# A change to a kernel

A Trainium2 kernel in Tile. Each change is traced through the code before it is run; then its result is given, and at the end why.

## The inputs

The reference program's inputs, by name, type and shape:

~~~text
x: float32 [32, 64, 1024]
itok_B_0_15: int32 [32]
itok_B_3_7: int32 [32]
L0_cond_weights: float32 [16, 64, 64]
L0_ffn_weight: float32 [1024, 1024]
L0_ffn_lora_A: float32 [8, 1024, 16]
L0_ffn_lora_B: float32 [8, 16, 1024]
L0_ffn_gw1: float32 [32, 1024]
L0_ffn_gb1: float32 [32]
L0_ffn_ln_gamma: float32 [32]
L0_ffn_ln_beta: float32 [32]
L0_ffn_gw2: float32 [8, 32]
L0_ffn_gb2: float32 [8]
L1_cond_weight: float32 [8, 1024, 1024]
L1_ffn_w_gate: float32 [2752, 1024]
L1_ffn_w_up: float32 [2752, 1024]
L1_ffn_w_down: float32 [1024, 2752]
~~~

## The kernel

This version passes the check below. Parts that the changes do not touch are left out, as marked.

~~~python
from contextlib import ExitStack
import numpy as np
import concourse.bass as bass
import concourse.tile as tile
from concourse import mybir
from concourse.bass import ds
from concourse._compat import with_exitstack
F32 = mybir.dt.float32
F16 = mybir.dt.float16
F8 = mybir.dt.float8e4
I32 = mybir.dt.int32
AF = mybir.ActivationFunctionType
ALU = mybir.AluOpType
AX = mybir.AxisListType
PSUM = bass.MemoryType.PSUM
DRAM = bass.MemoryType.DRAM
B, S, D = 32, 64, 1024
N = B * S
P = 128
KB = D // P
TB = 512
NTB = N // TB
# ... lines 23 to 25 left out
NL = 8
SLOTS = 17
E0, EN = 3, 5
I = 2752
NBLK = I // P
NJ = NBLK // 2
EPS = 1e-5
XS = 64.0
WS = 1024.0
DS = 1.0 / WS
# ... lines 36 to 58 left out
):
    nc = tc.nc
    V, A, G, T, SY = nc.vector, nc.scalar, nc.gpsimd, nc.tensor, nc.sync
    const = ctx.enter_context(tc.tile_pool(name="const", bufs=1))
    big = ctx.enter_context(tc.tile_pool(name="big", bufs=8))
    stp = ctx.enter_context(tc.tile_pool(name="stp", bufs=4))
    dram = ctx.enter_context(tc.tile_pool(name="dram", bufs=1, space=DRAM))
    x1d = dram.tile([KB // 2, NTB, P, 2, TB], F32, name="x1d")
    y1d = [dram.tile([SLOTS * P + N, w], F16, name=f"y1d{i}") for i, w in enumerate((1024, 512, 512))]
    y1e = dram.tile([SLOTS * P + TB, 512], F16, name="y1e")
# ... lines 69 to 72 left out
    sle_i = const.tile([1, 2, SLOTS], I32, name="sle_i")
    wru_i = const.tile([1, B], I32, name="wru_i")
    pru_i = const.tile([1, B], I32, name="pru_i")
    rare_i = const.tile([1, 1], I32, name="rare_i")
    ones32 = const.tile([P, P], F32, name="ones32")
    V.memset(ones32, 1.0)
    NACC = 44
    acc = const.tile([P, 3, NACC], F32, name="acc")
    V.memset(acc, 0.0)
    thr = const.tile([P, 8], F32, name="thr")
    wmp = ExitStack()
# ... lines 84 to 86 left out
    def split(hi, lo, src, scale, hi_eng=None, lo_eng=None):
        A.activation(hi, src, AF.Copy, scale=scale)
        (lo_eng or V).scalar_tensor_tensor(lo, src, scale, hi, ALU.mult, ALU.subtract)
    pvals = {}
    def pos_val(eng, b):
        if (eng, b) not in pvals:
            src, top = (pru_i, SLOTS * P + b * S) if eng is SY else (pos_i, min(b * P + S, SLOTS * P - S))
# ... lines 94 to 96 left out
    psB = ctx.enter_context(tc.tile_pool(name="psB", bufs=8, space=PSUM))
    l0 = ExitStack()
# ... lines 99 to 105 left out
    tabf = stp.tile([P, 16, S], F32, tag="st", name="tabf")
# ... lines 107 to 129 left out
    def router(t0, nt):
# ... lines 131 to 150 left out
        A.activation(var, var, AF.Sqrt, bias=epst, scale=1.0 / GH)
# ... lines 152 to 176 left out
        def top(src, o):
# ... lines 178 to 198 left out
        tb = q // 4
        y = y0[tb]
        cols = slice((q % 4) * P, (q % 4) * P + P)
        pg = psB.tile([P, 2, 160], F32, tag="ps", name=f"pg{q}")
# ... lines 203 to 208 left out
    def slot_table():
# ... lines 210 to 223 left out
        eq, m1, m2 = t("eq"), t("m1"), t("m2")
# ... lines 225 to 233 left out
        for _ in range(4):
            yield
        rkp = psB.tile([P, B], F32, tag="ps", name="rkp")[0:B]
# ... lines 237 to 269 left out
        for _ in range(4):
            yield
        sp = psB.tile([P, 2 * B + SLOTS], F32, tag="ps", name="sp")
        sep, sop, sfp = sp[0:B, 0:B], sp[0:B, B : 2 * B], sp[0:B, 2 * B :]
        for d, v in ((sep, m1), (sop, m3), (sfp, m4)):
            T.matmul(d, ones32[0:B, 0:B], v, start=True, stop=True)
            yield
        r = slice(0, 1)
        pf, so, rare, mx, sf = (t(nm, n)[r] for nm, n in (("pf", B), ("so", B), ("rare", 1), ("mx", 1), ("sf", SLOTS)))
        V.tensor_tensor(so, sop[r], half[r, 0:B], ALU.mult)
        yield
        V.tensor_tensor(pf, sep[r], ev[r, 0:B], ALU.mult)
# ... lines 282 to 284 left out
        V.scalar_tensor_tensor(pf, pf, 2.0, half[r, 0:B], ALU.mult, ALU.add)
        yield
        V.tensor_scalar(pf, pf, float(S), float(SLOTS * P - S), ALU.mult, ALU.min)
# ... lines 288 to 290 left out
        V.tensor_reduce(rare, ev[r, 0:B], AX.X, ALU.add)
        yield
        V.tensor_scalar(rare, rare, float(SLOTS), None, ALU.is_gt)
        yield
        V.tensor_scalar(so, idr[r], float(E0), None, ALU.is_lt)
        yield
        V.tensor_reduce(mx, so, AX.X, ALU.max)
# ... lines 298 to 300 left out
        V.tensor_copy(rare_i, rare)
        yield
        V.tensor_tensor(so, bat, pf, ALU.subtract)
        yield
        V.scalar_tensor_tensor(pf, so, rare, pf, ALU.mult, ALU.add)
        yield
        V.tensor_copy(pru_i, pf)
        yield
        V.tensor_scalar(wru_i, idr[r], 256.0, None, ALU.mult)
        yield
        V.tensor_scalar(sf, sfp[r], 256.0, -256.0 * E0, ALU.mult, ALU.add)
        yield
        V.tensor_scalar(sle_i[:, 0, :], sf, 0.0, None, ALU.max)
# ... lines 314 to 344 stand in the diff
            T.transpose(pt[:, t, :], tmp[:, tb * 4 + t, 0:128], eyes)
        sl_ = slice(tb * TB, tb * TB + TB)
        pf_ = pt.rearrange("p a b -> p (a b)")
        split(tws[:, 0, sl_], tws[:, 1, sl_], pf_, 1.0)
    wpool = wmp.enter_context(tc.tile_pool(name="wpool", bufs=2, side="right"))
    xtp = wmp.enter_context(tc.tile_pool(name="xtp", bufs=2, side="right"))
    wm = {}
    def load_wm(op):
        wm[op] = wpool.tile([P, 2, KB, 256], F16, tag="wm", name=f"wm{op}")
        for k in (0, 4):
            wf = stp.tile([P, 4, 256], F32, tag="st", name=f"wf{op}_{k}")
            SY.dma_start(wf, wmain[op, :, k : k + 4])
            yield
            split(wm[op][:, 0, k : k + 4], wm[op][:, 1, k : k + 4], wf, WS)
            yield
    def main_steps(op, o, tb):
        ps = psB.tile([P, TB], F32, tag="ps", name=f"ps{op}_{o}_{tb}")
        oc = slice(o * P, o * P + P)
        first = True
        for wh, yh in ((0, 0), (1, 0), (0, 1)):
            for k in range(KB):
                T.matmul(ps, wm[op][:, wh, k, oc], y0[tb][yh][:, k, :], start=first, stop=False)
                first = False
                yield ps
    def main_mm(op, o, tb):
        for ps in main_steps(op, o, tb):
            pass
        return ps
    def lora_mm(ps, op, o, tb):
        oc = slice(op * 256 + o * P, op * 256 + o * P + P)
        tk = slice(tb * TB, tb * TB + TB)
# ... lines 376 to 391 stand in the diff
                eng.tensor_copy(xsl[op][:, :, :, ds(pv, S)], hl[:, :, :, j * S : j * S + S])
    bb = nc.cur_bb.bb.instructions
    seen = [len(bb)]
    last_of = {}
    def strict():
        for ins in bb[seen[0] :]:
            e = ins.engine
            if e in (T.engine, V.engine, A.engine, G.engine, SY.engine):
                if e in last_of:
                    tc.add_manual_dep(
                        ins,
                        last_of[e],
                        mybir.DependencyInfo(mybir.DependencyClass.NoSync, mybir.DependencyReason.DATA),
                        reason="strict",
# ... lines 406 to 411 stand in the diff
                tc.add_manual_dep(
                    ins,
                    last_of[ins.engine],
                    mybir.DependencyInfo(mybir.DependencyClass.NoSync, mybir.DependencyReason.DATA),
                    reason="behind",
                )
    NQ = B // 2
    xf, xh, routers, tables = {}, {}, [], []
    POOL_LO = (8, 10, 12, 14)
    def fetch(q):
        if q < NQ:
            xf[q] = l0s.tile([P, D], F32, tag="xf", name=f"xf{q}", bufs=4)
            SY.dma_start(xf[q], x[q])
    def slack():
        for gen in (routers, tables, routers):
            if gen:
                run(gen[0])
    def split_x(q):
        if q >= NQ:
            return
        h = xh[q] = l0s.tile([P, 2, D], F16, tag="xh", name=f"xh{q}")
        A.activation(h[:, 0, :], xf[q], AF.Copy, scale=XS)
        if q in POOL_LO:
            G.tensor_tensor(xf[q], xf[q], c64.to_broadcast([P, D]), ALU.mult)
            G.tensor_tensor(h[:, 1, :], xf[q], h[:, 0, :], ALU.subtract)
        else:
            V.scalar_tensor_tensor(h[:, 1, :], xf[q], XS, h[:, 0, :], ALU.mult, ALU.subtract)
    def mix(q):
        tb = q // 4
        if q % 4 == 0:
            y0[tb] = [big.tile([P, KB, TB], F16, tag="big", name=f"y0_{tb}_{i}") for i in range(2)]
        y, h = y0[tb], xh[q]
        cols = slice((q % 4) * P, (q % 4) * P + P)
        for g in range(2):
            pc = psB.tile([P, 4, P], F32, tag="ps", name=f"pc{q}_{g}")
            for t in range(4):
                tt = slice((g * 4 + t) * P, (g * 4 + t) * P + P)
                T.matmul(pc[:, t, :], h[:, 0, tt], blk[:, q, 0, :], start=True, stop=False)
                T.matmul(pc[:, t, :], h[:, 0, tt], blk[:, q, 1, :], start=False, stop=False)
                T.matmul(pc[:, t, :], h[:, 1, tt], blk[:, q, 0, :], start=False, stop=True)
            split(y[0][:, g * 4 : g * 4 + 4, cols], y[1][:, g * 4 : g * 4 + 4, cols], pc, DS)
# ... lines 453 to 459 stand in the diff
    def ahead_steps():
        for u in order[:LA]:
            for n, ps in enumerate(main_steps(*u)):
                if n == 0:
                    ahead.append((ps, u))
                yield
    fill = ahead_steps()
    def run(gen, n=1):
        for _ in range(n):
            next(gen, None)
    A.activation(p1[:, 0:1], epst, AF.Sqrt)
    SY.dma_start(tabf, w0)
    SY.dma_start(crow, cond)
# ... lines 473 to 475 left out
    split(tab[:, :, 0, :], tab[:, :, 1, :], tabf, WS)
    for q in range(NQ):
        for h in range(2):
            b = 2 * q + h
            cv = G.value_load(crow[0:1, b : b + 1], min_val=0, max_val=15 * P)
            pr = slice(h * S, h * S + S)
            G.tensor_copy(
                blk[pr, q, :, h * S : h * S + S], tabw[pr, ds(cv, P)].rearrange("p (h d) -> p h d", h=2)
            )
    SY.dma_start(agf, ag)
# ... lines 486 to 488 left out
    split(ags[:, :, 0, :], ags[:, :, 1, :], agf, WS)
    SY.dma_start(gv, gvec.to_broadcast([P, gv.shape[1]]))
    wm0 = load_wm(0)
    ai = 0
    for q in range(NQ):
        fetch(q + 3)
        if q == 1:
            SY.dma_start(eyes, eye)
            run(wm0)
            tables.append(slot_table())
            run(tables[0])
        if q in (5, 9, 13):
            for r_ in routers:
                run(r_, 99)
            routers[:] = [router(q - 5, 4)]
        split_x(q + 2)
        slack()
        mix(q)
        if q >= 6:
            run(fill, 6)
        if q:
            down(q - 1)
# ... lines 511 to 517 stand in the diff
            lbf = stp.tile([P, D], F32, tag="st", name="lbf")
            SY.dma_start(lbf, lb)
        if q == 11:
            split(lbs[:, 0, :], lbs[:, 1, :], lbf, LBS)
    run(tables[0], 99)
    run(fill, 9)
    down(NQ - 1)
    run(routers[0], 99)
    lastr = router(NQ - 4, 4)
    run(lastr, 8)
    A.activation(p1[:, 0:1], epst, AF.Exp)
    run(lastr, 99)
    for _ in range(6):
        abs_step(ai)
        ai += 1
    run(fill, 58)
    cn = l0g.tile([P, 2, NE], F32, name="cn")
    V.tensor_reduce(cn[:, 0, :], oh1.rearrange("p t e -> p e t"), AX.X, ALU.add)
    V.tensor_reduce(cn[:, 1, :], oh2.rearrange("p t e -> p e t"), AX.X, ALU.add)
    cp = psB.tile([P, 2 * NE], F32, tag="ps", name="cp")
    T.matmul(cp, ones32, cn.rearrange("p k e -> p (k e)"), start=True, stop=True)
    A.activation(p2, p2, AF.Exp)
    V.tensor_scalar(p1, p2, 1.0, None, ALU.add)
    V.reciprocal(p1, p1)
    V.tensor_tensor(p2, p2, p1, ALU.mult)
    for _ in range(4):
        abs_step(ai)
        ai += 1
    run(fill, 10)
# ... lines 547 to 550 left out
    for o, p_, k in ((oh1, p1, 0), (oh2, p2, 1)):
        V.tensor_tensor(o, o, c3(p_), ALU.mult)
        V.tensor_tensor(o, o, b3(al[:, k, :]), ALU.mult)
    V.tensor_tensor(oh1, oh1, oh2, ALU.add)
    for tb in range(NTB):
        tv = tmp[:, tb * 4 : tb * 4 + 4, 0:128].rearrange("p t (e r) -> p t e r", r=R)
        V.tensor_tensor(
            tv, tv, oh1[:, tb * 4 : tb * 4 + 4, :].unsqueeze(3).to_broadcast([P, 4, NE, R]), ALU.mult
        )
    for tb in range(NTB):
        tw_block(tb)
        if tb == 0:
            run(fill, LA * 24)
# ... lines 564 to 635 stand in the diff
        return q
# ... lines 637 to 671 stand in the diff
        bound(qtail[:, h * 4 : h * 4 + 4], s_.bitcast(I32))
    yt = {}
    def load_y1(tb, part, js):
        k0, k1, src = ((0, 8, y1d[0]), None, (0, 4, y1d[1]), (4, 8, y1d[2] if tb else y1e))[part]
        key = (tb, part // 2)
        if key not in yt:
            yt[key] = (big if tb % 2 else big2).tile([P, KB, TB], F16, tag="big", name=f"yt{tb}_{part // 2}")
        for j in js:
            rv = pos_val(SY, tb * (TB // S) + j)
            SY.dma_start_transpose(yt[key][:, k0:k1, j * S : j * S + S], src[ds(rv, S), :])
    tt = {}
    def combos(tb, c):
        HT = TB // 2
        if c == 0:
            for c_ in range(2):
                tt[(tb, c_)] = big.tile([P, 2, 2, 4, HT], F16, tag="big", name=f"tt{tb}_{c_}")
        for k in range(2):
            z = big.tile([P, 8, HT], F32, tag="big", name=f"zy{tb}_{c}_{k}")
            for r in range(2):
                y = yt[(tb, r)]
                V.tensor_tensor(
                    z[:, 2 * r : 2 * r + 2].rearrange("p a b -> p (a b)"),
                    y[:, c * 4 + k, :], y[:, c * 4 + 2 + k, :], ALU.add,
                )
            V.tensor_tensor(z[:, 4:6], z[:, 1:4:2], z[:, 0:3:2], ALU.subtract)
            (V if tb == 0 else G).tensor_tensor(
                z[:, 6:8], z[:, 3:4].to_broadcast([P, 2, HT]), z[:, 1:5:3], ALU.subtract
            )
            V.tensor_tensor(z[:, 5], z[:, 4], z[:, 5], ALU.subtract)
            t = tt[(tb, c)]
            A.activation(t[:, k, 0], z[:, 4:8], AF.Copy)
            V.tensor_tensor(t[:, k, 1], z[:, 4:8], t[:, k, 0], ALU.subtract)
# ... lines 704 to 747 stand in the diff
                wf = wk[(c, k)].rearrange("p h e o -> p (h e o)")
                for j in range(gn):
                    s = g0 + j
                    xs = xsl[k // 2][:, :, k % 2, s * P : s * P + P]
                    for i, (xi, wi) in enumerate(((0, 0), (0, 1), (1, 0))):
                        T.matmul(
# ... lines 754 to 765 stand in the diff
            for yd_, c_ in ((yd, c0),) + (((y1e, 0),) if c == 3 and g0 < 8 else ()):
                G.dma_start(
# ... lines 768 to 787 stand in the diff
    xrp = ctx.enter_context(tc.tile_pool(name="xrp", bufs=2))
    ORDER = (1, 2, 5, 6, 7, 3, 4)
    PROD = {
        1: (A11, "B11"), 6: (S2, "T2"), 2: (A12, "B21"), 5: (S1, "T1"), 7: (S3, "T3"), 3: (S4, "B22"), 4: (A22, "T4"),
    }
    TI = {"T1": 0, "T4": 1, "T3": 2, "T2": 3}
    QI = {"B11": 0, "B21": 1, "B22": 2, "T1": 3, "T4": 4, "T3": 5, "T2": 6}
    qd, qpl = {}, {}
    for tb in range(NTB):
        def bsrc(which, kb, hl):
            c, k = kb // 2, kb % 2
            if which[0] == "T":
                return tt[(tb, c)][:, k, hl, TI[which], :]
            r, n = int(which[1]) - 1, int(which[2]) - 1
            return yt[(tb, r)][:, c * 4 + hl * 2 + k, n * HT : n * HT + HT]
# ... lines 803 to 813 stand in the diff
            nm = lambda j: f"qd{op}_{j}"
            qpl[op] = plp.tile([P, 4, P], F8, tag="qpl", name=f"qpl_{op}", bufs=3)
            for j in (A21, A11, A12, A22, S1, S2, S3, S4):
                q[j] = qdp.tile([P, NJ, P], F8, tag="qd", name=nm(j))
            qd[op] = q
            for n, d in ((0, q[A11]), (1, q[A12]), (3, q[A22]), (2, q[A21])):
                for h in range(2):
                    s_ = stp.tile([P, 5, P], F32, tag="st", name=f"ds{op}_{n}_{h}")
                    SY.dma_start(s_, wq[op, :, n * NJ + h * 5 : n * NJ + h * 5 + 5, :])
                    tc.keep_in_program_order(bound(d[:, h * 5 : h * 5 + 5], quotient(s_, 2)))
                    yield
            s_ = stp.tile([P, 4, P], F32, tag="st", name=f"ds{op}_p")
            SY.dma_start(s_, wq[op, :, 4 * NJ :, :])
            bound(qpl[op], quotient(s_, 2))
# ... lines 828 to 837 stand in the diff
            for j in (A11, A12, A22, S1, S2, S3, S4):
                tc.keep_in_program_order(SY.dma_start(qdd[op * 7 + j], qd[op][j].rearrange("p a b -> p (a b)")))
        def load_d(op):
            nm = lambda j: f"qe{tb}_{op}_{j}"
            qpl[op] = plp.tile([P, 4, P], F8, tag="qpl", name=f"qpe{tb}_{op}", bufs=3)
            SY.dma_start(qpl[op].rearrange("p a b -> p (a b)"), qpd[op])
            qd[op] = [None] * 7
            for j in (A11, A12, A22, S1, S2, S3, S4):
                qd[op][j] = qdp.tile([P, NJ, P], F8, tag="qd", name=nm(j))
                SY.dma_start(qd[op][j].rearrange("p a b -> p (a b)"), qdd[op * 7 + j])
        def quant_down():
# ... lines 849 to 854 left out
        groups = [(2 * j, 2 * j + 1) for j in range(NJ)] + [(NBLK - 1,)]
        ywork = [(p_, j) for p_ in (0, 2, 3) for j in range(TB // S)] if tb + 1 < NTB else []
# ... lines 857 to 859 left out
        for gi, g in enumerate(groups):
            if gi + 1 < len(groups):
                for i in groups[gi + 1]:
                    get_q(i)
            for p_, j in ywork[:3]:
                with tc.issue_after(sp_last[0].ins):
                    load_y1(tb + 1, p_, (j,))
            ywork = ywork[3:]
            nb = len(g)
            z = big.tile([P, 8, HT], F32, tag="big", name=f"z{tb}_{gi}")
# ... lines 870 to 873 left out
            for pi in ORDER:
                qi, which = PROD[pi]
                pk = new_ps(f"g{gi}_{pi}")
                for b, i in enumerate(g):
                    for kb in range(4):
                        for hl in range(2):
                            T.matmul(
                                pk[:, b, :], qg[i][:, qi, kb * P : kb * P + P], bsrc(which, kb, hl),
# ... lines 882 to 884 left out
                if pi == 1:
                    A.activation(za, pk, AF.Copy)
                elif pi == 2:
                    V.tensor_tensor(zd, pk, za, ALU.add)
                elif pi == 5:
                    A.activation(zc, pk, AF.Copy)
                elif pi == 6:
                    V.tensor_tensor(za, pk, za, ALU.add)
                    G.tensor_tensor(zb, za, zc, ALU.add)
                elif pi == 7:
                    V.tensor_tensor(za, pk, za, ALU.add)
                    G.tensor_tensor(zc, za, zc, ALU.add)
                elif pi == 3:
                    V.tensor_tensor(zb, pk, zb, ALU.add)
                    G.tensor_tensor(zb, zb, zc, ALU.mult)
# ... lines 900 to 903 left out
                if pi == 6 and pend:
                    pend.pop()()
            if nb == 2:
                qt = (big if gi >= 8 else inp).tile(
                    [P, 2, 7, HT], F16, tag="big" if gi >= 8 else "in", name=f"in{tb}_{gi}"
                )
                quads.append(qt)
                def finish_pair(z=z, qt=qt, za=za, zb=zb):
                    V.tensor_tensor(z[:, 4:6], zb, za, ALU.subtract)
                    (V if tb == 0 else G).tensor_tensor(z[:, 6:8], z[:, 3:4].to_broadcast([P, 2, HT]), z[:, 0:5:4], ALU.subtract)
                    V.tensor_tensor(z[:, 5], z[:, 4], z[:, 5], ALU.subtract)
                    tc.keep_in_program_order(A.activation(qt[:, 0], z[:, 1:8], AF.Copy, scale=gsc))
                    tc.keep_in_program_order(
                        V.scalar_tensor_tensor(qt[:, 1], z[:, 1:8], gsc, qt[:, 0], ALU.mult, ALU.subtract)
                    )
                pend.append(finish_pair)
            else:
                last = plp.tile([P, 2, 2, HT], F16, tag="last", name=f"last{tb}")
                A.activation(last[:, 0], z[:, 0:2], AF.Copy, scale=gsc)
                V.scalar_tensor_tensor(last[:, 1], z[:, 0:2], gsc, last[:, 0], ALU.mult, ALU.subtract)
        tail = plp.tile([P, TB], F16, tag="tail", name=f"tail{tb}")
        pt = psB.tile([P, TB], F32, tag="ps", name=f"pt{tb}")
        for k in range(KB):
            for hl in range(2):
                T.matmul(
                    pt, qtail[:, k, :], yt[(tb, k // 4)][:, (k // 2 % 2) * 4 + hl * 2 + k % 2, :],
                    start=(k == 0 and hl == 0), stop=(k == KB - 1 and hl == 1),
                )
        gt_ = xrp.tile([P, TB], F32, tag="gt", name=f"gt{tb}", bufs=1)
        A.activation(gt_[:64], pt[:64], AF.Copy)
        V.tensor_tensor(gt_[:64], pt[64:128], gt_[:64], ALU.mult)
        A.activation(tail[:64], gt_[:64], AF.Copy, scale=gsc[:64])
        V.scalar_tensor_tensor(tail[64:128], gt_[:64], gsc[:64], tail[:64], ALU.mult, ALU.subtract)
        if tb:
            load_d(0)
        for op in range(4):
            if op + 1 < 4:
                load_d(op + 1)
            xr = xrp.tile([P, 2, 2, HT], F32, tag="xr", name=f"xr{tb}_{op}")
            SY.dma_start(xr.rearrange("p r n t -> p r (n t)"), x1d[op, tb])
            z = big.tile([P, 8, HT], F32, tag="big", name=f"zd{tb}_{op}")
            def plain(dst, r, n, start):
                cols = slice(n * HT, n * HT + HT)
                for i, (w_, m_) in enumerate(((2 * r, last[:, 0, n]), (2 * r, last[:, 1, n]), (2 * r + 1, tail[:, cols]))):
                    T.matmul(dst, qpl[op][:, w_, :], m_, start=(start and i == 0), stop=(i == 2))
            def put(dst, pk):
                V.scalar_tensor_tensor(dst, pk, fsc, dst, ALU.mult, ALU.add)
            z1, z5, zu = z[:, 0], z[:, 1:2], z[:, 2:3]
            for pi in ORDER:
                qi, which = PROD[pi]
                pk = new_ps(f"d{op}_{pi}")[:, 0]
                rn = {3: (0, 1), 4: (1, 0)}.get(pi)
                for j in range(NJ):
                    for hl in range(2):
                        T.matmul(
                            pk, qd[op][qi][:, j, :], quads[j][:, hl, QI[which], :],
                            start=(j == 0 and hl == 0), stop=(rn is None and j == NJ - 1 and hl == 1),
# ... lines 961 to 963 left out
                if pi == 1:
                    A.activation(z1, pk, AF.Copy, scale=fsc)
                    G.tensor_tensor(xr[:, 0, 0], xr[:, 0, 0], z1, ALU.add)
                elif pi == 6:
# ... lines 968 to 985 left out
            if tb + 1 < NTB:
                if op in (1, 2):
                    combos(tb + 1, op - 1)
                if op == 3:
                    for i in groups[0]:
                        qg[i] = qsp.tile([P, 8, 512], F8, tag="qs", name=f"qh{tb + 1}_{i}")
                        SY.dma_start(qg[i][:, 0:7].rearrange("p a b -> p (a b)"), qgd[i])
def kernel(**inputs):
# ... lines 994 to 998 left out
    xt = x.reshape(N, D).T.reshape(4, 2, P, NTB, TB).transpose(0, 3, 2, 1, 4)
# ... lines 1000 to 1007 left out
    w1 = a["L1_cond_weight"].reshape(NL, 4, 256, KB, P).transpose(1, 3, 4, 0, 2)
# ... lines 1009 to 1016 left out
    wq = np.concatenate(
# ... lines 1018 to 1044 left out
        nc.dram_tensor(k, v.shape, mybir.dt.from_np(v.dtype), kind="ExternalInput").ap() for k, v in arrs.items()
# ... lines 1046 to 1052 left out
~~~

## The check

Each version is built for the chip and then run in the instruction-level simulator with its race detector on. The run must end, and the outputs must be finite and agree with the reference within bounds. A version can fail by a data race, a semaphore race, a deadlock, NaN or inf, wrong values, a read of memory that it has not written, or a refusal by the build. The simulator fills memory that was never written with NaN and refuses most reads of bytes that still belong to an earlier tile. Tile gives a tile its slot at its first write; tiles of one tag take their slots in the order in which the code first writes them, while other ready work may be reordered; a deadlock over slots is found when the kernel is built.

## Change 1, to the kernel above

~~~diff
--- before.py
+++ after.py
@@ -314,31 +314,35 @@
         yield
         V.tensor_scalar(sle_i[:, 1, :], sf, 0.0, 256.0 * EN, ALU.max, ALU.add)
         yield
-    def abs_step(i):
+    def abs_load(i):
         if i < 2 * NBLK:
             s_ = stp.tile([P, 4, 256], F32, tag="st", name=f"ab{i}")
             SY.dma_start(s_, gu[i // 2, :, (i % 2) * 4 : (i % 2) * 4 + 4])
-            for m in range(2):
-                v = s_[:, :, m * P : m * P + P]
-                A.activation(v, v, AF.Abs, accum_out=acc[:, m, i : i + 1])
         elif i == 2 * NBLK:
             s_ = stp.tile([P, KB, P], F32, tag="st", name=f"ab{i}")
             SY.dma_start(s_, gut)
+        else:
+            op, h = divmod(i - 2 * NBLK - 1, 6)
+            n = 8 if h < 5 else 4
+            s_ = stp.tile([P, n, P], F32, tag="st", name=f"ab{i}")
+            SY.dma_start(s_, wq[op, :, h * 8 : h * 8 + n, :])
+        return s_
+    def abs_work(i, s_):
+        def add(v, m, n, top=P):
+            A.activation(v, v, AF.Abs, accum_out=acc[0:top, m, n : n + 1])
+        if i <= 2 * NBLK:
+            w = P if i < 2 * NBLK else 64
             for m in range(2):
-                v = s_[:, :, m * 64 : m * 64 + 64]
-                A.activation(v, v, AF.Abs, accum_out=acc[:, m, i : i + 1])
-        elif i < 2 * NBLK + 25:
-            op, h = divmod(i - 2 * NBLK - 1, 6)
-            s_ = stp.tile([P, 8, P], F32, tag="st", name=f"ab{i}")
-            if h < 5:
-                SY.dma_start(s_, wq[op, :, h * 8 : h * 8 + 8, :])
-                A.activation(s_, s_, AF.Abs, accum_out=acc[:, 2, op * 5 + h : op * 5 + h + 1])
-            else:
-                SY.dma_start(s_[:, 0:4, :], wq[op, :, 40:44, :])
-                v = s_[:, 0:4:2, :]
-                A.activation(v, v, AF.Abs, accum_out=acc[:, 2, 20 + op : 21 + op])
-                v = s_[0:64, 1:4:2, :]
-                A.activation(v, v, AF.Abs, accum_out=acc[0:64, 2, 24 + op : 25 + op])
+                add(s_[:, :, m * w : m * w + w], m, i)
+            return
+        op, h = divmod(i - 2 * NBLK - 1, 6)
+        if h < 5:
+            add(s_, 2, op * 5 + h)
+        else:
+            add(s_[:, 0:4:2, :], 2, 20 + op)
+            add(s_[0:64, 1:4:2, :], 2, 24 + op, 64)
+    def abs_step(i):
+        abs_work(i, abs_load(i))
     def tw_block(tb):
         pt = psB.tile([P, 4, P], F32, tag="ps", name=f"pt{tb}")
         for t in range(4):
@@ -376,16 +380,18 @@
         for i, (wh, yh) in enumerate(((0, 0), (1, 0), (0, 1))):
             T.matmul(ps, lbs[:, wh, oc], tws[:, yh, tk], start=False, stop=(i == 2))
     xtiles = {}
+    def load_xt(n):
+        op, o, tb = order[n] if n < len(order) else (0, 1, 0)
+        if o == 0:
+            xtiles[(op, tb)] = xtp.tile([P, 2, TB], F32, tag="xt", name=f"xt{op}_{tb}", bufs=3)
+            SY.dma_start(xtiles[(op, tb)], xt[op, tb])
     def finish(ps, op, o, tb):
-        if o == 0:
-            xtiles[tb] = xtp.tile([P, 2, TB], F32, tag="xt", name=f"xt{op}_{tb}")
-            SY.dma_start(xtiles[tb], xt[op, tb])
-        xx = xtiles[tb]
+        xx = xtiles[(op, tb)]
         V.scalar_tensor_tensor(xx[:, o, :], ps, PS_, xx[:, o, :], ALU.mult, ALU.add)
         if o == 1:
-            G.dma_start(x1d[op, tb], xx)
             hl = xtp.tile([P, 2, 2, TB], F16, tag="hl", name=f"hl{op}_{tb}")
             split(hl[:, 0], hl[:, 1], xx, XS)
+            SY.dma_start(x1d[op, tb], xx)
             eng = V
             for j in range(TB // S):
                 pv = pos_val(eng, tb * (TB // S) + j)
@@ -406,6 +412,11 @@
                     )
                 last_of[e] = ins.name
         seen[0] = len(bb)
+    def start_strict(instrs):
+        nonlocal bb
+        bb = instrs
+        seen[0] = len(bb)
+        last_of.clear()
     def behind():
         for ins in bb[seen[0] :]:
             if ins.engine in last_of and ins.engine != SY.engine:
@@ -453,7 +464,7 @@
             slack()
     order = [(op, o, tb) for op in range(2) for tb in range(NTB) for o in range(2)]
     order += [
-        (op, o, tb) for op, tbs in ((2, (0, 1)), (3, (0, 1)), (3, (2, 3)), (2, (2, 3))) for tb in tbs for o in range(2)
+        (op, o, tb) for op, tbs in ((2,(0,1)),(3,(0,1)),(3,(2,3)),(2,(2,3))) for tb in tbs for o in range(2)
     ]
     LA = 6
     ahead = []
@@ -511,7 +522,7 @@
             slack()
         if q in (2, 3, 4):
             run(wm0)
-        if q >= 6:
+        if q >= 4:
             abs_step(ai)
             ai += 1
         if q == 9:
@@ -564,72 +575,23 @@
     wm1 = load_wm(1)
     run(wm1, 4)
     strict()
-    def scales():
-        sm = const.tile([P, 3], F32, name="sm")
-        V.tensor_reduce(sm, acc, AX.X, ALU.add)
-        tp = psB.tile([P, 3], F32, tag="ps", name="tp")
-        T.matmul(tp, ones32, sm, start=True, stop=True)
-        V.tensor_scalar(thr[:, 5:8], tp, 1.0 / (I * D), None, ALU.mult)
-        V.tensor_scalar(nin, thr[:, 5:8], EPS, -1.0, ALU.add, ALU.mult)
-        V.reciprocal(nin, nin)
-        V.tensor_tensor(gsc, thr[:, 5:6], thr[:, 6:7], ALU.mult)
-        V.tensor_scalar(gsc, gsc, 1.0 / XS, None, ALU.mult)
-        V.tensor_scalar(fsc, thr[:, 7:8], -1.0 / XS, None, ALU.mult)
     nin = const.tile([P, 3], F32, name="nin")
     gsc = const.tile([P, 1], F32, name="gsc")
     fsc = const.tile([P, 1], F32, name="fsc")
-    wk = {}
-    def load_w1(c, k):
-        pool, tag = (
-            (wkx, "wkx") if (c, k) in ((0, 6), (0, 7), (2, 0), (2, 1))
-            else (big2 if (c, k) in ((1, 0), (1, 1), (2, 2), (2, 3)) else big, "big")
-        )
-        t = pool.tile([P, 2, EN, 256], F16, tag=tag, name=f"wk{c}_{k}")
-        wk[(c, k)] = t
-        for e, n in ((0, 3), (3, EN - 3)):
-            s_ = stp.tile([P, n, 256], F32, tag="st", name=f"w1s{c}_{k}_{e}")
-            SY.dma_start(s_, w1[c, k, :, E0 + e : E0 + e + n])
-            split(t[:, 0, e : e + n], t[:, 1, e : e + n], s_, WS)
-    l0.close()
-    xslp = ExitStack()
-    xpool = xslp.enter_context(tc.tile_pool(name="xslp", bufs=1))
-    wkx = xslp.enter_context(tc.tile_pool(name="wkx", bufs=2))
-    xsl = []
-    for op in range(4):
-        t = xpool.tile([P, 2, 2, SLOTS * P], F16, name=f"xsl{op}")
-        G.memset(t.rearrange("p a b c -> p (a b c)").bitcast(F32), 0.0)
-        xsl.append(t)
-    for ps, u in ahead:
-        lora_mm(ps, *u)
-        finish(ps, *u)
-    es = []
-    for n_, u in enumerate(order[LA:]):
-        op, o, tb = u
-        if (op, o) == (1, 0) and tb in (0, 3):
-            run(load_wm(2 + tb // 3), 4)
-        ps = main_mm(*u)
-        lora_mm(ps, *u)
-        finish(ps, *u)
-        if n_ == 0:
-            rare_v = nc.values_load(rare_i[0:1, 0:1], min_val=0, max_val=1)
-        for _ in range(4):
-            abs_step(ai)
-            ai += 1
-        if n_ < SLOTS:
-            es.append([
-                T.value_load(sle_i[0:1, h, n_ : n_ + 1], min_val=h * EN * 256, max_val=(h * EN + EN - 1) * 256)
-                for h in range(2)
-            ])
-    KS = (0, 1, 2, 3, 6, 7, 4, 5)
-    for k in KS:
-        load_w1(0, k)
-    behind()
-    wmp.close()
-    YD = ((y1d[0], 0), (y1d[0], 512), (y1d[1], 0), (y1d[2], 0))
-    big2 = ctx.enter_context(tc.tile_pool(name="big2", bufs=2, side="right"))
-    qsp = ctx.enter_context(tc.tile_pool(name="qsp", bufs=4, side="right"))
-    cd = ExitStack()
-    cdp = cd.enter_context(tc.tile_pool(name="cdp", bufs=2, side="right"))
+    def scales(m0, m1):
+        sm = const.tile([P, m1 - m0], F32, name=f"sm{m0}")
+        V.tensor_reduce(sm, acc[:, m0:m1, :], AX.X, ALU.add)
+        tp = psB.tile([P, m1 - m0], F32, tag="ps", name=f"tp{m0}")
+        T.matmul(tp, ones32, sm, start=True, stop=True)
+        th, iv = thr[:, m0:m1], nin[:, m0:m1]
+        V.tensor_scalar(th, tp, 1.0 / (I * D), None, ALU.mult)
+        V.tensor_scalar(iv, th, EPS, -1.0, ALU.add, ALU.mult)
+        V.reciprocal(iv, iv)
+        if m0 == 0:
+            V.tensor_tensor(gsc, thr[:, 0:1], thr[:, 1:2], ALU.mult)
+            V.tensor_scalar(gsc, gsc, 1.0 / XS, None, ALU.mult)
+        else:
+            V.tensor_scalar(fsc, thr[:, 2:3], -1.0 / XS, None, ALU.mult)
     def quotient(src, m):
         q = src.bitcast(I32)
         A.activation(q, src, AF.Copy, scale=nin[:, m : m + 1])
@@ -637,35 +599,128 @@
     def bound(dst, q):
         return V.tensor_scalar(dst, q, -1.0, 1.0, ALU.max, ALU.min, saturate=False)
     A11, A12, A22, S1, S2, S3, S4, A21 = range(8)
-    def left_sums(q, only=None):
-        sums = (
-            (S1, A21, A22, ALU.add),
-            (S2, S1, A11, ALU.subtract),
-            (S3, A11, A21, ALU.subtract),
-            (S4, A12, S2, ALU.subtract),
-        )
-        for d, a, b, op in sums if only is None else sums[only : only + 1]:
+    def left_sums(q, which):
+        sums = {
+            S1: (A21, A22, ALU.add),
+            S2: (S1, A11, ALU.subtract),
+            S3: (A11, A21, ALU.subtract),
+            S4: (A12, S2, ALU.subtract),
+        }
+        ins = None
+        for d in which:
+            a, b, op = sums[d]
             ins = G.tensor_tensor(q[d], q[a], q[b], op, saturate=False)
-            if only is not None:
-                tc.keep_in_program_order(ins)
+        return ins
     qg, sp_last = {}, [None]
-    def quant_gu(i, h):
-        if h == 0:
-            qg[i] = qsp.tile([P, 8, 512], F8, tag="qs", name=f"qg{i}")
-        q = qg[i]
+    def quant_load(i, h):
         s_ = stp.tile([P, 4, 256], F32, tag="st", name=f"gs{i}_{h}")
         sp_last[0] = SY.dma_start(s_, gu[i, :, h * 4 : h * 4 + 4])
+        return s_
+    def quant_gu(i, h, pool):
+        quant_work(i, h, pool, quant_load(i, h))
+    def quant_work(i, h, pool, s_):
+        if h == 0:
+            qg[i] = pool.tile([P, 8, 512], F8, tag="qs", name=f"qg{i}")
+        q = qg[i]
         for m in range(2):
             quotient(s_[:, :, m * P : m * P + P], m)
         d = q[:, A12 : A22 + 1] if h else q[:, A11 : A21 + 1 : A21 - A11]
         bound(d.rearrange("p m (k o) -> p k m o", o=P), s_.bitcast(I32).rearrange("p k (m o) -> p k m o", m=2))
-        if h == 1:
-            left_sums([q[:, j] for j in range(8)])
+        if h == 0:
+            left_sums([q[:, j] for j in range(8)], (S3,))
+        else:
+            left_sums([q[:, j] for j in range(8)], (S1, S2, S4))
             G.dma_start(qgd[i], q[:, 0:7].rearrange("p a b -> p (a b)"))
+    wk = {}
+    W1X = {(1, 2), (1, 3), (1, 4), (1, 5), (2, 6), (2, 7), (3, 0), (3, 1)}
+    E2 = ((0, 3), (3, EN - 3))
+    def w1_load(c, k, e):
+        e0, n = E2[e]
+        s_ = stp.tile([P, n, 256], F32, tag="st", name=f"w1s{c}_{k}_{e}")
+        SY.dma_start(s_, w1[c, k, :, E0 + e0 : E0 + e0 + n])
+        return s_
+    def w1_work(c, k, e, s_):
+        if e == 0:
+            pool, tag = (w1x, "w1") if (c, k) in W1X else (big2 if (c, k) in ((1, 0), (1, 1)) else big, "big")
+            t = pool.tile([P, 2, EN, 256], F16, tag=tag, name=f"wk{c}_{k}")
+            wk[(c, k)] = t
+        t, (e0, n) = wk[(c, k)], E2[e]
+        split(t[:, 0, e0 : e0 + n], t[:, 1, e0 : e0 + n], s_, WS)
+    def load_w1(c, k):
+        for e in range(2):
+            w1_work(c, k, e, w1_load(c, k, e))
+    l0.close()
+    xslp = ExitStack()
+    xpool = xslp.enter_context(tc.tile_pool(name="xslp", bufs=1))
+    qmp = ExitStack()
+    qm = qmp.enter_context(tc.tile_pool(name="qm", bufs=2))
+    xsl = []
+    for op in range(4):
+        t = xpool.tile([P, 2, 2, SLOTS * P], F16, name=f"xsl{op}")
+        G.memset(t.rearrange("p a b c -> p (a b c)").bitcast(F32), 0.0)
+        xsl.append(t)
+    for n_ in range(1):
+        load_xt(n_)
+    for n_, (ps, u) in enumerate(ahead):
+        load_xt(n_ + 1)
+        lora_mm(ps, *u)
+        finish(ps, *u)
+    es = []
+    KS = (0, 1, 2, 3, 6, 7, 4, 5)
+    W1AT = (19, 19, 20, 20, 24, 24, 25, 25)
+    NGU, NABS, nquant = 2 * NBLK + 1, 2 * NBLK + 25, 0
+    for n_, u in enumerate(order[LA:]):
+        op, o, tb = u
+        if (op, o) == (1, 0) and tb in (0, 3):
+            run(load_wm(2 + tb // 3), 4)
+        load_xt(n_ + LA + 1)
+        ps = main_mm(*u)
+        lora_mm(ps, *u)
+        finish(ps, *u)
+        if n_ == 0:
+            rare_v = nc.values_load(rare_i[0:1, 0:1], min_val=0, max_val=1)
+        if ai >= NGU:
+            started -= 1
+            if started == 0:
+                scales(0, 2)
+        for _ in range(4 if ai < NGU else 1 if n_ < 22 else 0):
+            if ai < NABS:
+                abs_step(ai)
+                ai += 1
+                if ai == NGU:
+                    started = 3
+                    break
+        if ai >= NGU and started <= 0 and n_ < 22:
+            for _ in range(1):
+                quant_gu(*divmod(nquant, 2), qm)
+                nquant += 1
+        for k, at in zip(KS, W1AT):
+            if n_ == at:
+                load_w1(0, k)
+        if n_ < SLOTS:
+            es.append([
+                T.value_load(sle_i[0:1, h, n_ : n_ + 1], min_val=h * EN * 256, max_val=(h * EN + EN - 1) * 256)
+                for h in range(2)
+            ])
+    if nquant % 2:
+        quant_gu(nquant // 2, 1, qm)
+        nquant += 1
+    print("AI", ai, NGU, NABS, nquant)
+    behind()
+    qmp.close()
+    wmp.close()
+    YD = ((y1d[0], 0), (y1d[0], 512), (y1d[1], 0), (y1d[2], 0))
+    big2 = ctx.enter_context(tc.tile_pool(name="big2", bufs=2, side="right"))
+    qsp = ctx.enter_context(tc.tile_pool(name="qsp", bufs=3, side="right"))
+    cd = ExitStack()
+    cdp = cd.enter_context(tc.tile_pool(name="cdp", bufs=2, side="right"))
+    w1x = cd.enter_context(tc.tile_pool(name="w1x", bufs=4, side="right"))
     qtail = const.tile([P, KB, P], F8, name="qtail")
-    def quant_tail(h):
+    def tail_load(h):
         s_ = stp.tile([P, 4, P], F32, tag="st", name=f"gst{h}")
         SY.dma_start(s_, gut[:, h * 4 : h * 4 + 4])
+        return s_
+    def tail_work(h, s_):
         for m in range(2):
             c_ = slice(m * 64, m * 64 + 64)
             quotient(s_[:, :, c_], m)
@@ -704,44 +759,64 @@
     def rare_ids():
         pks = [psB.tile([S, 256], F32, tag="ps", name=f"pr{c}") for c in range(4)]
         with tc.If(rare_v > 0):
-            with tc.tile_pool(name="rp", bufs=2, side="right") as rp:
-                for b in range(B):
-                    wv = SY.value_load(wru_i[0:1, b : b + 1], min_val=0, max_val=(NL - 1) * 256)
-                    t0 = b % (TB // S) * S
-                    for k in range(KB):
-                        xr_ = rp.tile([P, S], F32, tag="rx", name=f"rx{b}_{k}")
-                        SY.dma_start(xr_, x1d[k // 2, b // (TB // S), :, k % 2, t0 : t0 + S])
-                        xs = rp.tile([P, 2, S], F16, tag="rh", name=f"rh{b}_{k}")
-                        split(xs[:, 0], xs[:, 1], xr_, XS)
-                        s_ = stp.tile([P, 4, 256], F32, tag="st", name=f"rs{b}_{k}")
-                        SY.dma_start(s_, w1[:, k].rearrange("c p e o -> p c (e o)")[:, :, ds(wv, 256)])
-                        wr = cdp.tile([P, 2, 4, 256], F16, tag="yo", name=f"wr{b}_{k}")
-                        split(wr[:, 0], wr[:, 1], s_, WS)
-                        for c in range(4):
-                            for i, (xi, wi) in enumerate(((0, 0), (0, 1), (1, 0))):
-                                T.matmul(
-                                    pks[c], xs[:, xi, :], wr[:, wi, c], start=(k == 0 and i == 0), stop=(k == KB - 1 and i == 2)
-                                )
+            for b in range(B):
+                wv = SY.value_load(wru_i[0:1, b : b + 1], min_val=0, max_val=(NL - 1) * 256)
+                t0 = b % (TB // S) * S
+                for k in range(KB):
+                    xr_ = stp.tile([P, S], F32, tag="st", name=f"rx{b}_{k}")
+                    SY.dma_start(xr_, x1d[k // 2, b // (TB // S), :, k % 2, t0 : t0 + S])
+                    xs = stp.tile([P, 2, S], F16, tag="st", name=f"rh{b}_{k}")
+                    split(xs[:, 0], xs[:, 1], xr_, XS)
+                    s_ = stp.tile([P, 4, 256], F32, tag="st", name=f"rs{b}_{k}")
+                    SY.dma_start(s_, w1[:, k].rearrange("c p e o -> p c (e o)")[:, :, ds(wv, 256)])
+                    wr = cdp.tile([P, 2, 4, 256], F16, tag="yo", name=f"wr{b}_{k}")
+                    split(wr[:, 0], wr[:, 1], s_, WS)
                     for c in range(4):
-                        yo = rp.tile([S, 2, 256], F16, tag="ro", name=f"ro{c}_{b}")
-                        split(yo[:, 0, :], yo[:, 1, :], pks[c], DS)
-                        yd, c0 = YD[c]
-                        r0 = SLOTS * P + b * S
-                        for yd_, c_ in ((yd, c0),) + (((y1e, 0),) if c == 3 and b < TB // S else ()):
-                            G.dma_start(yd_[r0 : r0 + S, c_ : c_ + 512], yo.rearrange("p h o -> p (h o)"))
-    NC = 4
-    NPRE = tuple(range(NBLK))
-    pre = [lambda h=h: quant_tail(h) for h in range(2)] + [lambda i=i, h=h: quant_gu(i, h) for i in NPRE for h in range(2)]
-    share = {0: (0, 4, 4, 4, 0), 1: (3, 3, 3, 3, 0), 2: (3, 3, 3, 3, 0), 3: (3, 3, 3, 3, 0)}
+                        for i, (xi, wi) in enumerate(((0, 0), (0, 1), (1, 0))):
+                            T.matmul(
+                                pks[c], xs[:, xi, :], wr[:, wi, c], start=(k == 0 and i == 0), stop=(k == KB - 1 and i == 2)
+                            )
+                for c in range(4):
+                    yo = cdp.tile([S, 2, 256], F16, tag="yo", name=f"ro{c}_{b}")
+                    split(yo[:, 0, :], yo[:, 1, :], pks[c], DS)
+                    yd, c0 = YD[c]
+                    r0 = SLOTS * P + b * S
+                    for yd_, c_ in ((yd, c0),) + (((y1e, 0),) if c == 3 and b < TB // S else ()):
+                        G.dma_start(yd_[r0 : r0 + S, c_ : c_ + 512], yo.rearrange("p h o -> p (h o)"))
+    NC, AHEAD = 4, 4
+    SHARE = ((1, 2, 2, 1, 1), (1, 2, 2, 1, 2), (1, 2, 2, 1, 2), (1, 1, 1, 0, 0))
+    DABS = (2, 2, 2, 2)
+    W1GI = ((0, 1,), (2, 3,), (4, 5,), (6,), (7,))
+    GROUPS = ((0, 4), (4, 4), (8, 3), (11, 3), (14, 3))
+    items = [("q", (i // 2, i % 2)) for i in range(nquant, 2 * NBLK)] + [("t", (h,)) for h in range(2)]
+    dabs = [("a", (i,)) for i in range(ai, NABS)]
+    loads = {"q": quant_load, "t": tail_load, "a": abs_load, "w": w1_load}
+    works = {"q": lambda i, h, s_: quant_work(i, h, qsp, s_), "t": tail_work, "a": abs_work, "w": w1_work}
+    def take(its, n):
+        r = its[:n]
+        its[:n] = []
+        return r
+    plan = []
+    for c in range(NC):
+        for gi in range(len(GROUPS)):
+            p_ = [("w", (c + 1, k, e)) for k in W1GI[gi] for e in range(2)] if c + 1 < NC else []
+            if c or gi:
+                p_ += take(dabs, DABS[c]) + take(items, SHARE[c][gi])
+            plan.append(p_)
+    print("LEFT", len(dabs), len(items))
+    plan[-1] += dabs + items
+    queue = [it for p_ in plan for it in p_]
+    loaded, done = [], [0]
+    def run_items(its):
+        for kind, v in its:
+            while len(loaded) < min(len(queue), done[0] + AHEAD):
+                kd, v_ = queue[len(loaded)]
+                loaded.append(loads[kd](*v_))
+            works[kind](*v, loaded[done[0]])
+            done[0] += 1
     for c in range(NC):
         yd, c0 = YD[c]
-        if c == 3:
-            load_y1(0, 0, range(TB // S))
-            load_y1(0, 2, range(TB // S))
-        for gi, (g0, gn) in enumerate(((0, 4), (4, 4), (8, 3), (11, 3), (14, 3))):
-            if gi == 4 and c + 1 < NC:
-                for k in range(2, KB):
-                    load_w1(c + 1, k)
+        for gi, (g0, gn) in enumerate(GROUPS):
             pss = [psB.tile([P, 256], F32, tag="ps", name=f"pk{c}_{g0 + j}") for j in range(gn)]
             ks = KS if c == 0 else range(KB)
             for k in ks:
@@ -754,12 +829,17 @@
                             pss[j], xs[:, xi, :], wf[:, ds(es[s][wi], 256)],
                             start=(k == ks[0] and i == 0), stop=(k == ks[-1] and i == 2),
                         )
-            if gi == 0:
-                if c == 0:
-                    rare_ids()
-                if c + 1 < NC:
-                    for k in range(2):
-                        load_w1(c + 1, k)
+            if gi == 0 and c == 0:
+                rare_ids()
+                start_strict(nc.cur_bb.bb.instructions)
+            run_items(plan[c * len(GROUPS) + gi])
+            if c == 3:
+                if gi == 1:
+                    load_y1(0, 0, range(TB // S))
+                if gi == 1:
+                    load_y1(0, 2, range(TB // S))
+                if gi == 2:
+                    load_y1(0, 3, range(TB // S))
             yo = cdp.tile([P, 4, 2, 256], F16, tag="yo", name=f"yo{c}_{g0}")
             for j in range(gn):
                 split(yo[:, j, 0, :], yo[:, j, 1, :], pss[j], DS)
@@ -768,20 +848,19 @@
                     yd_[g0 * P : g0 * P + gn * P, c_ : c_ + 512].rearrange("(s p) w -> p s w", p=P),
                     yo[:, 0:gn].rearrange("p s h o -> p s (h o)"),
                 )
-            if c == 0 and gi == 0:
-                scales()
-            for _ in range(share[c][gi]):
-                if pre:
-                    pre.pop(0)()
-            if c == 3 and gi == 1:
-                load_y1(0, 3, range(TB // S))
-    for f in pre:
-        f()
+            if (c, gi) == (2,0):
+                scales(2, 3)
+            for c_, at in ((0, 3), (1, 4)):
+                if c == 3 and gi == at:
+                    combos(0, c_)
+    strict()
     cd.close()
     xslp.close()
-    for c in range(2):
-        combos(0, c)
+    for c_, at in ((0, 3), (1, 4)):
+        if at > 4:
+            combos(0, c_)
     HT = TB // 2
+    qsq = ctx.enter_context(tc.tile_pool(name="qsq", bufs=1, side="right"))
     inp = ctx.enter_context(tc.tile_pool(name="inp", bufs=8))
     plp = ctx.enter_context(tc.tile_pool(name="plp", bufs=2))
     qdp = ctx.enter_context(tc.tile_pool(name="qdp", bufs=12))
@@ -803,11 +882,8 @@
         def new_ps(nm):
             return psB.tile([P, 2, HT], F32, tag="ps", name=f"{nm}_{tb}")
         def get_q(i):
-            if tb == 0 and i not in NPRE:
-                for h in range(2):
-                    quant_gu(i, h)
-            else:
-                qg[i] = qsp.tile([P, 8, 512], F8, tag="qs", name=f"qh{tb}_{i}")
+            if True:
+                qg[i] = (qsq if i % 4 == 3 else qsp).tile([P, 8, 512], F8, tag="qs", name=f"qh{tb}_{i}")
                 sp_last[0] = SY.dma_start(qg[i][:, 0:7].rearrange("p a b -> p (a b)"), qgd[i])
         def quant_d(op, prev):
             q = [None] * 8
@@ -828,10 +904,10 @@
             yield
             if prev is not None:
                 put_d(prev)
-            for i in range(4):
+            for i in (S1, S2, S3, S4):
                 for h in range(2):
                     cut = lambda v: v[:, h * 5 : h * 5 + 5]
-                    left_sums([cut(v) for v in q], i)
+                    tc.keep_in_program_order(left_sums([cut(v) for v in q], (i,)))
                     yield
         def put_d(op):
             tc.keep_in_program_order(SY.dma_start(qpd[op], qpl[op].rearrange("p a b -> p (a b)")))
~~~

### Trace

1. Hunks in order.
- `abs_step` split into `abs_load`/`abs_work`; tag "st" (4 slots), same `acc` columns.
- `load_xt` prefetch, tag "xt" now `bufs=3`; `x1d` store moved from G to SY.
- `start_strict` added; `order` respaced only.
- `abs_step` starts at q >= 4.
- `scales(m0, m1)` writes `thr[:, 0:3]`, `nin`, `gsc`, `fsc`, PSUM `tp`; `wkx` removed.
- `quant_gu` and `load_w1` split into load and work; pools `qm` (2), `w1x` (4), `qsp` 4 to 3; quantising starts in the main loop.
- `rare_ids`: `rx`, `rh` move to "st", `ro` to "yo".
- `plan`/`run_items` with `AHEAD` = 4; `scales(2, 3)` at (2,0); `combos(0, ·)` moved inside c = 3; new `strict()`; pool `qsq`.
- `get_q` always loads `qgd`; `left_sums` takes names.

2. Abs count. NBLK = 21, NGU = 43, NABS = 67. Before the main loop q = 4..15 gives 12, plus 6 and 4: ai = 22. Trips n_ = 0..4 bring it to 42; n_ = 5 runs item 42, sets `started = 3` and breaks. Is `started` read unset? The first read needs `ai >= NGU`, after the assignment. It falls to 0 at n_ = 8, where `scales(0, 2)` runs. Trips 6..21 add one each, so ai = 59 and `dabs` = 59..66. The `acc` columns for m = 2 are 0..27, as before. Nothing is unset here.

3. Who writes `nin` first? `quant_gu` needs `started <= 0`, first true at n_ = 8 after `scales(0, 2)`, whose reduce covers items 0..42. Trips 8..21 give nquant = 14, blocks 0..6. `dabs` is taken two per group: (0,1) to (0,4) consume all 8, before `scales(2, 3)` at (2,0). `nin[:, 2]` and `fsc` are read only in `quant_d` and the down loop. `acc` is memset at the top. Each read follows its write.

4. Items. 28 "q" plus 2 "t" = 30. `SHARE` with (0,0) skipped: 6 + 8 + 8 + 3 = 25, so 5 are left for `plan[-1]`, group (3,4): q (19,1), (20,0), (20,1), t0, t1. Every `qgd[0..20]` is stored before `get_q`. S3 at h = 0 reads A11 and A21, both written by the h = 0 `bound`; S1, S2, S4 follow in dependency order. The store takes slots 0:7, all written. The sums are sound.

5. "xt" and "st". `load_xt(n+1)` fires only for o = 0, so at most the current tile, the next and one still storing are live: 3 slots. For n = 32 the fallback has o = 1 and loads nothing. In `run_items` loads done..done+3 are live: item 0's work sees loads 0..3, and load 4 is issued after work 0, which frees its slot. Four of four. `rare_ids` runs before the first load, and in it at most `rx` and `rh`, or `rh` and `rs`, must be live in "st" together, with `rh` and `rs` freed by later instructions of the same trip. After (3,4) the queue is empty. Those counts fit.

6. "big" (8 slots) entering c = 0. The main loop's last units are op 3 (tb 2, 3) at n_ = 18..21 and op 2 (tb 2, 3) at 22..25. y0[0], y0[1] end at n_ = 17, freeing 4 slots for `W1AT` 19, 19, 20, 20. y0[2] ends at n_ = 23, freeing 2 for 24, 24. y0[3] ends with `main_mm` at n_ = 25, freeing 2 for 25, 25. All 8 `wk[(0, k)]` fit, and they stay live until the matmuls of (0,4).

7. c = 1 weights. k0, k1 go to `big2`, k2..5 to `w1x` (4), k6 at gi = 3 and k7 at gi = 4 to `big`. At (0,3) `w1_work(1, 6, 0)` needs a "big" slot while all 8 hold `wk[(0, ·)]`, freed only by the (0,4) matmuls. Can those run without it? They need `pss` for (0,4): PSUM "ps" has 8 slots, (0,3) holds 3, (0,4) needs 3, and (0,2)'s are already evacuated in program order. The matmuls read `xsl` and `wk[(0, ·)]`, all written in the main loop, before w(1,6). So TensorE can run (0,4), provided three banks are free.

8. Does `strict()` close a cycle? `start_strict` and the later `strict()` chain every engine in program order over the c loops. ScalarE order at (0,3): split of w(1,6), then the `yo` splits of (0,3). ScalarE blocks on the slot, so (0,3)'s banks stay held: 3. `pks` were freed with the If; (0,2)'s splits precede on both A and V. Free banks: 5, so (0,4) gets 3. In (0,4) k runs in `KS` order, k = 0 first, and its `wk` is released after the first k step. No cycle. The `W1GI` timing relies on this one-group lookahead.

9. c = 2 weights, during c = 1. `big` then holds (1,6), (1,7); k0..5 take the other six; k6 at gi = 3 and k7 at gi = 4 go to `w1x`, held by (1,2..5), freed by (1,4)'s matmuls: same pattern as step 8, banks 3 + 3. c = 3 weights, during c = 2: `w1x` holds (2,6), (2,7), so (3,0), (3,1) take the two free. `big` holds (2,0..5); (3,2), (3,3) at gi = 1 take the two free. At gi = 2, (3,4) needs a third slot, and all 8 are held: six by c = 2, two by c = 3.

10. Follow (2,2). The first "big" release comes from `wk[(2, 0)]`, last read by the k = 0 matmuls of (2,4). ScalarE stands at the split of w(3,4), ahead of the `yo` splits of (2,2) in the chain, so (2,2)'s 3 banks stay held. TensorE runs (2,3) into 3 more banks, whose evacuation is also behind the blocked split. (2,4) needs 3 banks; 8 − 6 = 2 are free. `tp` from (2,0) has been released. In (2,4), k = 0 runs j = 0, j = 1, then j = 2 needs the third bank: `pss[2]` is first written at k = 0, j = 2, and that matmul also reads `wk[(2, 0)]`. So the tile is not released until a ninth bank exists. The same holds for every other (2,k), since TensorE is chained behind that matmul.

11. Is the chain real? `strict()` adds an edge from each instruction to `last_of[e]` for V and A over `bb[seen[0]:]`, and `start_strict` points `bb` at the block after the If. The cycle: A split w(3,4) waits for a "big" slot, which waits for the (2,4) j = 2 matmul, which waits for a bank, which waits for the A split of `yo` (2,2), chained behind w(3,4). Rechecking the holders: `W1X` lacks (3,2..7) and (2,0..5), and `big2` is used only for (1,0), (1,1), so (3,4) is in `big`. (1,6), (1,7) were freed at (1,4), which supplied the two slots for (3,2), (3,3). The count of 8 stands, and the cycle is closed on every schedule.

12. Remaining places. At c = 3, `big` would hold (3,2..7) while `combos(0, 0)` at gi = 3 wants `tt` and `z`; lines for `tt` first writes give three slots against two free, with (3,4)'s matmuls able to free more. `load_y1(0, 3)` reads `y1e` rows after groups 0, 1; Tile tracks those DRAM tiles. `HT` inside `combos` is local. The SBUF total cannot be formed, since several pools are left out; `wkx` and one `qsp` slot go, `w1x` (20 KiB) and `qm` (8 KiB) come, so an allocation refusal remains possible.

13. Weighing. The slot cycle at (2,2) follows from printed lines: eight "big" slots full, six of eight banks pinned, and the strict chain forbidding the reorder that would free them. It is certain if allocation succeeds and would be found at build. An SBUF overflow is possible but unshown. The forecast is a deadlock.

Verdict before the run: it deadlocks (chance of passing: 14 in 100).

### Result

The version deadlocked.

~~~text
DeadlockException: Deadlock detected!
Tile gs15_1_11966 (needed by I-11967, InstDMACopy from kernel.py::617) is waiting for a slot of tag 'st' of pool 'stp' (bufs=4); all of that tag's slots are held by w1s3_4_0_11856, w1s3_4_1_11860, w1s3_5_0_11869, w1s3_5_1_11961.
Tile wk3_4_11963 (needed by I-11964, InstActivation from kernel.py::88) is waiting for a slot of tag 'big' of pool 'big' (bufs=8); all of that tag's slots are held by wk2_0_11096, wk2_1_11105, wk2_2_11231, wk2_3_11240, wk2_4_11350, wk2_5_11359, wk3_2_11844, wk3_3_11853.
Tile pk2_16_12106 (needed by I-12113, InstMatmult from kernel.py::828) is waiting for a slot of tag 'ps' of pool 'psB' (bufs=8); all of that tag's slots are held by pk2_10_11888, pk2_11_12003, pk2_12_12004, pk2_13_12005, pk2_14_12104, pk2_15_12105, pk2_8_11886, pk2_9_11887.
If the tiles on a line above must be live at the same time, raise bufs= for their tag or give some of them another tag.
  line 1124, in kernel: with tile.TileContext(nc) as tc:
~~~

## Trying a fix

Steps 10 and 11 found it: `wk3_4` waits on the eight `big` tiles `wk2_0`–`wk2_5`, `wk3_2`, `wk3_3`; `pk2_16` waits on eight banks `pk2_8`–`pk2_15`. `gs15_1` merely waits behind the blocked `w1s3` tiles. `W1X` sets it off; (3,4) and (3,5) need free slots.

~~~diff
--- before.py
+++ after.py
@@ -633,5 +633,5 @@
             G.dma_start(qgd[i], q[:, 0:7].rearrange("p a b -> p (a b)"))
     wk = {}
-    W1X = {(1, 2), (1, 3), (1, 4), (1, 5), (2, 6), (2, 7), (3, 0), (3, 1)}
+    W1X = {(1, 2), (1, 3), (1, 4), (1, 5), (3, 0), (3, 1), (3, 2), (3, 3)}
     E2 = ((0, 3), (3, EN - 3))
     def w1_load(c, k, e):
@@ -642,5 +642,5 @@
     def w1_work(c, k, e, s_):
         if e == 0:
-            pool, tag = (w1x, "w1") if (c, k) in W1X else (big2 if (c, k) in ((1, 0), (1, 1)) else big, "big")
+            pool, tag = (w1x, "w1") if (c, k) in W1X else (big2 if (c, k) in ((1, 0), (1, 1), (2, 6), (2, 7)) else big, "big")
             t = pool.tile([P, 2, EN, 256], F16, tag=tag, name=f"wk{c}_{k}")
             wk[(c, k)] = t
~~~

`wk2_6` and `wk2_7` follow `wk1_0` and `wk1_1` into `big2` with one group of lookahead, six banks. `w1x` then takes `wk3_0`–`wk3_3`, `big` has two slots for `wk3_4` and `wk3_5`, and `wk3_6` waits only on group (2,4). At c = 3 four `big` slots are free for `combos`, and `big2` is empty before `load_y1`. No pool grows. The unrun tail, with `qsq` and left-out lines, could still hide a deadlock or race; a pass is more likely. Chance of passing: 73 in 100.

The patched version passed the check.

The run confirms the forecast: nothing behind the cycle fails, `qsq` and `combos` included. It shows nothing about a chip, where it was not run. The patch cures the fault by moving weights between existing pools, with `W1GI`, `AHEAD` and the `strict()` chain kept. It gives up the early freedom of `big2`: its `yt` tiles now wait for `wk2_6` and `wk2_7` to be read in (2,4). No further place needs mending.

## Why change 1 failed

A slot returns only after its tile's last access, and the chain forbids moving a blocked instruction behind later ones; the first half comes from the allocation rule, the second from the code of `strict()`. Before the change, `load_w1` ran for k = 2..7 only at `gi == 4`, after the earlier groups' `yo` splits, so the last group always had banks in which to run and release the weights. The chain over these groups is new as well: the change adds `start_strict` after `rare_ids()` and the `strict()` behind the loop.

On a chip. The build stops while the instructions are being ordered, so no program exists and nothing reaches a chip.

The trace in hindsight. The forecast was right, and steps 9 to 11 decided it. Slips that did not affect the outcome: step 6 says "y0[0], y0[1] end at n_ = 17", but y0[0] ends at n_ = 15. Step 11 says "`big2` is used only for (1,0), (1,1)", but `load_y1` also takes `yt` from it for even tb. The quantising item that waits in the message, number 31, confirms the counts of steps 3 and 4: 14 + 17 = 31. Step 8's release of `pks` with the If and step 11's reading of `nc.cur_bb` rested on builder behaviour; step 3's "read only" spans left-out lines. Step 12's space doubt is settled: the patched version changes no pool's size and passed. Step 12's "three slots against two free" overcounts: `combos(0, 0)` writes only `tt[(0, 0)]` and two `z` tiles, and the last read of the first `z` precedes the first write of the second, so two slots are needed at once.

To carry over. When a prefetch into a full pool tag stands inside a region chained in program order, find the instruction that frees the needed slot. Then, for every tag that the instructions up to that release need, PSUM included, count the slots pinned behind the blocked instruction against the tag's `bufs`.
